# A change to a kernel

A Trainium2 kernel in Tile. Each change is traced through the code before it is run; then its result is given, and at the end why.

## The kernel

This version passes the check below. Lines that stand in the diff are not repeated here, as marked.

~~~python
from contextlib import ExitStack
import concourse.bass as bass
import concourse.tile as tile
from concourse import mybir
from concourse.masks import make_identity
from concourse._compat import with_exitstack
F32 = mybir.dt.float32
I32 = mybir.dt.int32
AF = mybir.ActivationFunctionType
ALU = mybir.AluOpType
AX = mybir.AxisListType
PSUM = bass.MemoryType.PSUM
P = 128
NEG = -1.0e30
EPS = 1e-5
@with_exitstack
def kernel_body(ctx: ExitStack, tc: tile.TileContext, a: dict, out: bass.AP):
    nc = tc.nc
    NB, S, D = a["x"].shape
    assert S == P
    T = NB * S
    KD = D // P
    H, HD = 16, 16
    HH = H // KD
    VW = HD + 2
    GB = 4
    NG = NB // GB
    GT = GB * S
    E0, F0 = a["L0_ffn_W2"].shape[0], a["L0_ffn_W2"].shape[1]
# ... lines 30 to 37 stand in the diff
    ps_t = ctx.enter_context(tc.tile_pool(name="ps_t", bufs=2, space=PSUM))
    ps_o = ctx.enter_context(tc.tile_pool(name="ps_o", bufs=2, space=PSUM))
    def psum_a(name):
        return ps_a.tile([P, 2, 512], F32, tag="a", name=name)
    def psum_t(name):
        return ps_t.tile([P, 512], F32, tag="t", name=name)
# ... lines 44 to 83 stand in the diff
        load_w("L1_ffn_router_w", E1, nc.gpsimd),
    ]
    router_b = load_row("L1_ffn_router_b", E1, nc.gpsimd)
# ... lines 87 to 94 stand in the diff
    nc.gpsimd.memset(expo, -0.5)
    causal = const.tile([P, P], F32, name="causal")
    nc.gpsimd.memset(causal, 0.0)
    nc.gpsimd.affine_select(
        out=causal, in_=causal, compare_op=ALU.is_ge, fill=NEG,
        base=0, pattern=[[-1, P]], channel_multiplier=1,
    )
    heads = const.tile([P, HH], F32, name="heads")
    nc.gpsimd.memset(heads, 1.0)
    nc.gpsimd.affine_select(
        out=heads, in_=heads, compare_op=ALU.is_ge, fill=0.0,
        base=0, pattern=[[-HD, HH]], channel_multiplier=1,
    )
    nc.gpsimd.affine_select(
        out=heads, in_=heads, compare_op=ALU.is_ge, fill=0.0,
        base=HD - 1, pattern=[[HD, HH]], channel_multiplier=-1,
    )
    rank = const.tile([P, E0], F32, name="rank")
    nc.gpsimd.iota(
# ... lines 114 to 126 stand in the diff
            nc.vector.bn_stats(st[:, i, :], x_sb[:, g * GB + i, :])
            nc.vector.bn_aggr(mv[:, i, :], st[:, i, :])
        rstd = small.tile([P, GB], F32, tag="rstd", name=f"rstd_{name}")
        nc.gpsimd.tensor_scalar(rstd, mv[:, :, 1], EPS, None, ALU.add)
        nc.gpsimd.tensor_tensor(rstd, rstd, expo, ALU.pow)
# ... lines 132 to 138 stand in the diff
                    ALU.subtract, ALU.mult,
                )
                for k in range(KD):
                    c = k * 2 + j
                    nc.tensor.transpose(
                        pt[:, c * P : (c + 1) * P], xn[:, k * P : (k + 1) * P], ident
                    )
            nc.scalar.copy(
# ... lines 147 to 153 stand in the diff
            groups = {}
            def prepare(g):
                n = f"{layer}_{g}"
                cT = ap.tile([P, KD, GT], F32, tag="cT", name=f"cT_{n}")
                nc.sync.dma_start(
                    cT,
                    a["ctxT"][:, g * GT : (g + 1) * GT].rearrange("(k p) t -> p k t", p=P),
                )
                if layer == 0 and g + 1 < NG:
                    load_x(g + 1)
                kT = ap.tile([P, KD, GT], F32, tag="kT", name=f"kT_{n}")
                ps = psum_a(f"psk_{n}")
                for m in range(KD):
                    for k in range(KD):
                        nc.tensor.matmul(
                            ps[:, m, :], w["Wk"][:, k, m * P : (m + 1) * P], cT[:, k, :],
                            start=(k == 0), stop=(k == KD - 1),
                        )
                for m in range(KD):
                    nc.scalar.activation(
                        kT[:, m, :], ps[:, m, :], AF.Identity, bias=w["bk"][:, m : m + 1]
                    )
                v = ap.tile([P, GB, H, VW], F32, tag="v", name=f"v_{n}")
                nc.gpsimd.memset(v[:, :, :, HD : HD + 1], 1.0)
                for i in range(GB):
                    ps = psum_o(f"psv_{n}_{i}")
                    for k in range(KD):
                        nc.tensor.matmul(
                            ps[:, :D], cT[:, k, i * P : (i + 1) * P], w["Wv"][:, k, :],
                            start=(k == 0), stop=(k == KD - 1),
                        )
                    nc.vector.tensor_tensor(
                        v[:, i, :, 0:HD],
                        ps[:, :D].rearrange("p (h d) -> p h d", d=HD),
                        w["bv"].rearrange("p (h d) -> p h d", d=HD),
                        ALU.add,
                    )
                nT = ap.tile([P, KD, GT], F32, tag="nT", name=f"nT_{n}")
                norm_T(g, nT, 0, f"q{n}")
                qT = ap.tile([P, KD, GT], F32, tag="qT", name=f"qT_{n}")
                ps = psum_a(f"psq_{n}")
                for m in range(KD):
                    for k in range(KD):
                        nc.tensor.matmul(
                            ps[:, m, :], w["Wq"][:, k, m * P : (m + 1) * P], nT[:, k, :],
                            start=(k == 0), stop=(k == KD - 1),
                        )
                for m in range(KD):
                    nc.vector.tensor_scalar(
                        qT[:, m, :], ps[:, m, :], w["bq"][:, m : m + 1], None, ALU.add
                    )
                groups[g] = (qT, kT, v)
            def scores(b, m):
# ... lines 207 to 213 stand in the diff
                    heads.unsqueeze(2).broadcast_to([P, HH, P]),
                    ALU.mult,
                )
                ps = psum_a(f"pss_{n}")
                kdf = kd.rearrange("p h k -> p (h k)")
                for j in range(2):
                    nc.tensor.matmul(
                        ps[:, j, :], qT[:, m, cols], kdf[:, j * 512 : (j + 1) * 512],
# ... lines 222 to 228 stand in the diff
                    )
                    s = p
                mx = small.tile([P, HH], F32, tag="mx", name=f"mx_{n}")
                nc.vector.tensor_reduce(mx, s, AX.X, ALU.max)
                nc.vector.tensor_tensor(
                    p, s, mx.unsqueeze(2).broadcast_to([P, HH, P]), ALU.subtract
                )
                scale = QK_SCALE if layer == 0 else qscale[:, b : b + 1]
                nc.scalar.activation(p, p, AF.Exp, scale=scale)
                return p
            av = {}
            def values(b, m, p):
                n = f"{layer}_{b}_{m}"
                v = groups[b // GB][2]
                if m == 0:
                    av[b] = psum_o(f"pso_{n}")
                o = av[b]
                for j in range(2):
# ... lines 247 to 253 stand in the diff
                        nc.tensor.matmul(
                            o[:, h * VW : h * VW + HD + 1],
                            pT[:, i * P : (i + 1) * P],
                            v[:, b % GB, h, 0 : HD + 1],
                            start=True, stop=True,
                        )
            def finish(b):
                n = f"{layer}_{b}"
                o = av.pop(b)[:, : H * VW].rearrange("p (h d) -> p h d", d=VW)
                rs = small.tile([P, H], F32, tag="rs", name=f"rs_{n}")
                nc.vector.reciprocal(rs, o[:, :, HD])
                osb = ap.tile([P, H, HD], F32, tag="osb", name=f"osb_{n}")
                nc.vector.tensor_tensor(
                    osb, o[:, :, 0:HD], rs.unsqueeze(2).broadcast_to([P, H, HD]), ALU.mult
                )
                of = osb.rearrange("p h d -> p (h d)")
                pt = psum_t(f"ot_{n}")
                for k in range(KD):
                    nc.tensor.transpose(
                        pt[:, k * P : (k + 1) * P], of[:, k * P : (k + 1) * P], ident
                    )
                oT = ap.tile([P, D], F32, tag="oT", name=f"oT_{n}")
                nc.scalar.copy(oT, pt[:, :D])
                py = psum_o(f"py_{n}")
                for k in range(KD):
                    nc.tensor.matmul(
                        py[:, :D], oT[:, k * P : (k + 1) * P], w["Wo"][:, k, :],
                        start=(k == 0), stop=(k == KD - 1),
                    )
                y = ap.tile([P, D], F32, tag="y", name=f"y_{n}")
                nc.vector.tensor_tensor(y, py[:, :D], w["bo"], ALU.add)
                nc.vector.scalar_tensor_tensor(
# ... lines 286 to 298 stand in the diff
                src = ps[:, : GB * E].rearrange("p (b e) -> p b e", e=E)
                if layer == 0:
                    nc.vector.tensor_copy(dst, src)
                else:
# ... lines 303 to 308 stand in the diff
                todo.setdefault(u, []).append((fn, args))
            prepare(0)
            u = 0
            while u < len(units) or todo:
                if u < len(units):
                    b, m = units[u]
                    if u % (GB * KD) == GB * KD - 3 and b // GB + 1 < NG:
                        prepare(b // GB + 1)
                    later(u + 1, values, b, m, scores(b, m))
                    if m == KD - 1:
                        later(u + 2, finish, b)
                        if b % GB == GB - 1:
                            later(u + 4, route, b // GB)
# ... lines 322 to 340 stand in the diff
            if i == 0:
                cur = tmp("rest")
                nc.vector.scalar_tensor_tensor(cur, hot, NEG, sc, ALU.mult, ALU.add)
        return found
    def combine(cg, found, gates, layer, E, name):
        shape = [P, NB, E]
        (h1, _), (h2, _) = found
        for h, gate in zip((h1, h2), gates):
# ... lines 349 to 359 stand in the diff
    nc.vector.tensor_tensor(lg0, lg0, mx0.unsqueeze(2).broadcast_to(shape0), ALU.subtract)
    nc.scalar.activation(lg0, lg0, AF.Exp)
    sm0 = small.tile([P, NB], F32, name="sm0", bufs=1)
    nc.vector.tensor_reduce(sm0, lg0, AX.X, ALU.add)
    nc.vector.reciprocal(sm0, sm0)
    nc.vector.tensor_tensor(lg0, lg0, sm0.unsqueeze(2).broadcast_to(shape0), ALU.mult)
    found0 = top2(lg0, E0, "r0")
    combine(cg0, found0, [m for _, m in found0], 0, E0, "r0")
    with tc.tile_pool(name="f0", bufs=3) as fp:
        def up0(e, tb, w1, nch):
            hT = fp.tile([P, 2, GT], F32, tag="hT", name=f"h0_{e}_{tb}")
            for c in range(nch):
                ps = psum_a(f"pu0_{e}_{tb}_{c}")
                for j in range(2):
                    col = (j * nch + c) * P
                    for k in range(KD):
                        nc.tensor.matmul(
                            ps[:, j, :], w1[:, k, col : col + P],
                            xnT[:, k, tb * GT : (tb + 1) * GT],
                            start=(k == 0), stop=(k == KD - 1),
                        )
                sg = fp.tile([P, GT], F32, tag="sg", name=f"sg_{e}_{tb}_{c}")
                nc.scalar.activation(sg, ps[:, 1, :], AF.Silu)
                nc.vector.tensor_tensor(hT[:, c, :], ps[:, 0, :], sg, ALU.mult)
            return hT
        def down0(e, tb, hT, w2, nch):
            for i in range(0, GB, 2):
                po = psum_o(f"po0_{e}_{tb}_{i}")
                for j in range(2):
                    for c in range(nch):
                        nc.tensor.matmul(
                            po[:, j * D : (j + 1) * D],
                            hT[:, c, (i + j) * P : (i + j + 1) * P],
                            w2[:, c, :],
                            start=(c == 0), stop=(c == nch - 1),
                        )
                for j in range(2):
                    t = tb * GB + i + j
                    gate = tgf[:, 0:1] if e < 0 else cg0[:, t, e : e + 1]
                    nc.vector.scalar_tensor_tensor(
                        x_sb[:, t, :], po[:, j * D : (j + 1) * D], gate, x_sb[:, t, :],
                        ALU.mult, ALU.add,
                    )
        pending = None
        for e in range(-1, E0):
            if e < 0:
                w1, w2, nch = ws1, ws2, 2
            else:
                w1 = w0p.tile([P, KD, 2 * F0], F32, tag="w1", name=f"w01_{e}")
                nc.sync.dma_start(w1, a["L0_ffn_W1"][e].rearrange("(k p) f -> p k f", p=P))
                w2 = w0p.tile([P, 1, D], F32, tag="w2", name=f"w02_{e}")
                nc.sync.dma_start(w2[:, 0, :], a["L0_ffn_W2"][e])
                nch = 1
            for tb in range(NG):
                hT = up0(e, tb, w1, nch)
                if pending is not None:
# ... lines 416 to 507 stand in the diff
    a = {k: v for k, v in n.items() if k not in ("ctx_1024", "mask_BxS_ik0")}
    d = n["x"].shape[-1]
    a["ctxT"] = n["ctx_1024"].reshape(-1, d).T
    a["mask"] = n["mask_BxS_ik0"].T
    for layer in range(2):
        for s in ("q", "k"):
            a[f"L{layer}_xattn_b{s}"] = n[f"L{layer}_xattn_b{s}"].reshape(-1, P).T
    for s in ("q", "k", "v", "o"):
        a[f"L1_xattn_W{s}"] = n[f"L1_xattn_W{s}"].T
    a["L0_ffn_Wg"] = n["L0_ffn_Wg"].T
    a["L1_ffn_b1"] = n["L1_ffn_b1"].reshape(-1, P).T
    return {k: np.ascontiguousarray(v) for k, v in a.items()}
def kernel(**inputs):
    import numpy as _np
    import concourse.bacc as _bacc
    import concourse.tile as _tile
    from concourse import mybir as _mybir
    from concourse.bass_utils import run_bass_kernel_spmd as _run
    nc = _bacc.Bacc("TRN2", target_bir_lowering=False, num_devices=1)
    shape = tuple(inputs["x"].shape)
    arrays, args = {}, {}
    for name, v in _laid_out(inputs).items():
        arrays[f"in_{name}_dram"] = v
        args[name] = nc.dram_tensor(
            f"in_{name}_dram", v.shape, _mybir.dt.from_np(v.dtype), kind="ExternalInput"
        ).ap()
    out = nc.dram_tensor(
        "out_0_dram", shape, _mybir.dt.from_np(_np.dtype("float32")), kind="ExternalOutput"
    ).ap()
    with _tile.TileContext(nc) as tc:
        kernel_body(tc, args, out)
    r = _run(nc, [arrays], core_ids=[0])
    return r.results[0]["out_0_dram"]
~~~

## The check

Each version is built for the chip and then run in the instruction-level simulator with its race detector on. The run must end, and the outputs must be finite and agree with the reference within bounds. A version can fail by a data race, a semaphore race, a deadlock, NaN or inf, wrong values, a read of memory that it has not written, or a refusal by the build. The simulator fills memory that was never written with NaN and refuses most reads of bytes that still belong to an earlier tile. Tile gives a tile its slot at its first write; tiles of one tag take their slots in the order in which the code first writes them, while other ready work may be reordered; a deadlock over slots is found when the kernel is built.

## Change 1, to the kernel above

~~~diff
--- before.py
+++ after.py
@@ -30,8 +30,11 @@
     E1, F1 = a["L1_ffn_W1"].shape[0], a["L1_ffn_W1"].shape[2]
     FC1 = F1 // P
     QK_SCALE = 0.25
+    NT1 = 2 * T // P + E1 - 1
+    RW = D + 4
     const = ctx.enter_context(tc.tile_pool(name="const", bufs=1))
     res = ctx.enter_context(tc.tile_pool(name="res", bufs=1))
+    x0p = ExitStack()
     wp = ctx.enter_context(tc.tile_pool(name="wp", bufs=1))
     small = ctx.enter_context(tc.tile_pool(name="small", bufs=3))
     ps_a = ctx.enter_context(tc.tile_pool(name="ps_a", bufs=2, space=PSUM))
@@ -44,40 +47,39 @@
     def psum_o(name):
         return ps_o.tile([P, 512], F32, tag="o", name=name)
     x_sb = res.tile([P, NB, D], F32, name="x_sb")
-    xnT = res.tile([P, KD, T], F32, name="xnT")
+    xnp = x0p.enter_context(tc.tile_pool(name="xnp", bufs=1))
+    xnT = xnp.tile([P, KD, T], F32, name="xnT")
     def load_x(g):
         nc.sync.dma_start(
             x_sb[:, g * GB : (g + 1) * GB, :],
             a["x"][g * GB : (g + 1) * GB].rearrange("b p d -> p b d"),
         )
-    def load_cols(name, shape, engine):
-        t = const.tile(shape, a[name].dtype, name=f"c_{name}")
+    def load_cols(name, shape, engine, pool=None):
+        t = (pool or const).tile(shape, a[name].dtype, name=f"c_{name}")
         engine.dma_start(t, a[name])
         return t
-    def load_row(name, n, engine):
-        t = const.tile([P, n], F32, name=f"r_{name}")
+    def load_row(name, n, engine, pool=None):
+        t = (pool or const).tile([P, n], F32, name=f"r_{name}")
         engine.dma_start(t, a[name].rearrange("(o n) -> o n", o=1).broadcast_to([P, n]))
         return t
-    def load_w(name, n, engine):
-        t = wp.tile([P, KD, n], F32, name=f"w_{name}")
+    def load_w(name, n, engine, pool=None):
+        t = (pool or wp).tile([P, KD, n], F32, name=f"w_{name}")
         engine.dma_start(t, a[name].rearrange("(k p) n -> p k n", p=P))
         return t
     load_x(0)
-    attn_w = []
-    for layer in range(2):
-        eng = nc.scalar if layer == 0 else nc.gpsimd
+    def load_attn(layer, eng, pool):
         pre = f"L{layer}_xattn_"
         w = {}
         for s in ("k", "q", "v", "o"):
-            w["W" + s] = load_w(pre + "W" + s, D, eng)
+            w["W" + s] = load_w(pre + "W" + s, D, eng, pool)
             if s in ("k", "q"):
-                w["b" + s] = load_cols(pre + "b" + s, [P, KD], eng)
+                w["b" + s] = load_cols(pre + "b" + s, [P, KD], eng, pool)
             else:
-                w["b" + s] = load_row(pre + "b" + s, D, eng)
-        attn_w.append(w)
-        if layer == 0:
-            gx = load_row("g_xattn", 2, eng)
-            gf = load_row("g_ffn", 2, eng)
+                w["b" + s] = load_row(pre + "b" + s, D, eng, pool)
+        return w
+    attn_w = [load_attn(0, nc.scalar, xnp)]
+    gx = load_row("g_xattn", 2, nc.scalar)
+    gf = load_row("g_ffn", 2, nc.scalar)
     mask_i = load_cols("mask", [P, NB], nc.gpsimd)
     router_w = [
         load_w("L0_ffn_Wg", E0, nc.gpsimd),
@@ -87,8 +89,8 @@
     b1_sb = load_cols("L1_ffn_b1", [P, E1 * FC1], nc.gpsimd)
     b2_sb = const.tile([E1, D], F32, name="b2_sb")
     nc.gpsimd.dma_start(b2_sb, a["L1_ffn_b2"])
-    ws1 = load_w("L0_ffn_Ws1", 2 * D, nc.gpsimd)
-    ws2 = load_w("L0_ffn_Ws2", D, nc.gpsimd)
+    ws1 = load_w("L0_ffn_Ws1", 2 * D, nc.gpsimd, xnp)
+    ws2 = load_w("L0_ffn_Ws2", D, nc.gpsimd, xnp)
     ident = const.tile([P, P], F32, name="ident")
     make_identity(nc, ident)
     expo = const.tile([P, GB], F32, name="expo")
@@ -114,13 +116,51 @@
         rank, pattern=[[-1, E0]], base=E0, channel_multiplier=0,
         allow_small_or_imprecise_dtypes=True,
     )
+    tri = const.tile([P, P], F32, name="tri")
+    nc.gpsimd.memset(tri, 1.0)
+    nc.gpsimd.affine_select(
+        out=tri, in_=tri, compare_op=ALU.is_gt, fill=0.0,
+        base=0, pattern=[[1, P]], channel_multiplier=-1,
+    )
+    ones = const.tile([P, P], F32, name="ones")
+    nc.gpsimd.memset(ones, 1.0)
+    pidx = const.tile([P, 1], F32, name="pidx")
+    nc.gpsimd.iota(
+        pidx, pattern=[[0, 1]], base=0, channel_multiplier=1,
+        allow_small_or_imprecise_dtypes=True,
+    )
+    spare = const.tile([P, 1], I32, name="spare")
+    nc.gpsimd.iota(spare, pattern=[[0, 1]], base=T, channel_multiplier=1)
+    tokid = const.tile([P, NB], I32, name="tokid")
+    nc.gpsimd.iota(tokid, pattern=[[S, NB]], base=0, channel_multiplier=1)
+    eidx = const.tile([P, E1], F32, name="eidx")
+    nc.gpsimd.iota(
+        eidx, pattern=[[1, E1]], base=0, channel_multiplier=0,
+        allow_small_or_imprecise_dtypes=True,
+    )
+    ebase = const.tile([P, E1], F32, name="ebase")
+    nc.gpsimd.iota(
+        ebase, pattern=[[T, E1]], base=0, channel_multiplier=0,
+        allow_small_or_imprecise_dtypes=True,
+    )
+    iidx = const.tile([P, NT1], F32, name="iidx")
+    nc.gpsimd.iota(
+        iidx, pattern=[[1, NT1]], base=0, channel_multiplier=0,
+        allow_small_or_imprecise_dtypes=True,
+    )
+    low = const.tile([P, E1, E1], F32, name="low")
+    nc.gpsimd.memset(low, 1.0)
+    nc.gpsimd.affine_select(
+        out=low, in_=low, compare_op=ALU.is_ge, fill=0.0,
+        base=0, pattern=[[1, E1], [-1, E1]], channel_multiplier=0,
+    )
     tgx = const.tile([P, 2], F32, name="tgx")
     nc.scalar.activation(tgx, gx, AF.Tanh)
     tgf = const.tile([P, 2], F32, name="tgf")
     nc.scalar.activation(tgf, gf, AF.Tanh)
     qscale = const.tile([P, NB], F32, name="qscale")
     nc.vector.tensor_scalar(qscale, mask_i, 0.0, QK_SCALE, ALU.not_equal, ALU.mult)
-    def norm_T(g, dst, off, name):
+    def norm_T(g, dst, off, name, rows=None):
         st = small.tile([P, GB, 6], F32, tag="st", name=f"st_{name}")
         mv = small.tile([P, GB, 2], F32, tag="mv", name=f"mv_{name}")
         for i in range(GB):
@@ -132,7 +172,10 @@
         for i in range(0, GB, 2):
             pt = psum_t(f"nt_{name}_{i}")
             for j in range(2):
-                xn = small.tile([P, D], F32, tag="xn", name=f"xn_{name}_{i + j}")
+                if rows is None:
+                    xn = small.tile([P, D], F32, tag="xn", name=f"xn_{name}_{i + j}")
+                else:
+                    xn = rows[:, i + j, :D]
                 nc.vector.tensor_scalar(
                     xn, x_sb[:, g * GB + i + j, :],
                     mv[:, i + j, 0:1], rstd[:, i + j : i + j + 1],
@@ -147,7 +190,7 @@
                 dst[:, :, off + i * P : off + (i + 2) * P],
                 pt.rearrange("p (k t) -> p k t", k=KD),
             )
-    def attention(layer, logits, E):
+    def attention(layer, logits, E, dispatch=None):
         w = attn_w[layer]
         rw = router_w[layer]
         with tc.tile_pool(name=f"at{layer}", bufs=2) as ap:
@@ -207,7 +250,7 @@
                 n = f"{layer}_{b}_{m}"
                 qT, kT, _ = groups[b // GB]
                 cols = slice((b % GB) * P, (b % GB + 1) * P)
-                kd = ap.tile([P, HH, P], F32, tag="kd", name=f"kd_{n}", bufs=3)
+                kd = ap.tile([P, HH, P], F32, tag="kd", name=f"kd_{n}", bufs=3 - layer)
                 nc.gpsimd.tensor_tensor(
                     kd,
                     kT[:, m, cols].unsqueeze(1).broadcast_to([P, HH, P]),
@@ -222,7 +265,7 @@
                         start=True, stop=True,
                     )
                 s = ps.rearrange("p j (h k) -> p (j h) k", k=P)
-                p = ap.tile([P, HH, P], F32, tag="p", name=f"p_{n}", bufs=4)
+                p = ap.tile([P, HH, P], F32, tag="p", name=f"p_{n}", bufs=4 - layer)
                 if layer == 0:
                     nc.vector.tensor_tensor(
                         p, s, causal.unsqueeze(1).broadcast_to([P, HH, P]), ALU.add
@@ -247,7 +290,7 @@
                     pt = psum_t(f"pt_{n}_{j}")
                     for i in range(4):
                         nc.tensor.transpose(pt[:, i * P : (i + 1) * P], p[:, j * 4 + i, :], ident)
-                    pT = ap.tile([P, 512], F32, tag="pT", name=f"pT_{n}_{j}", bufs=4)
+                    pT = ap.tile([P, 512], F32, tag="pT", name=f"pT_{n}_{j}", bufs=4 - layer)
                     nc.scalar.copy(pT, pt)
                     for i in range(4):
                         h = m * HH + j * 4 + i
@@ -286,13 +329,19 @@
                     x_sb[:, b, :], y, tgx[:, layer : layer + 1], x_sb[:, b, :], ALU.mult, ALU.add
                 )
             def route(g):
-                norm_T(g, xnT, g * GT, f"f{layer}_{g}")
+                rows = None
+                if dispatch is None:
+                    xnT_g, t0 = xnT, g * GT
+                else:
+                    rows = rowp.tile([P, GB, RW], F32, tag="rows", name=f"rows_{g}")
+                    xnT_g, t0 = ap.tile([P, KD, GT], F32, tag="nT", name=f"xg_{g}"), 0
+                norm_T(g, xnT_g, t0, f"f{layer}_{g}", rows)
                 ps = psum_o(f"pr_{layer}_{g}")
                 for i in range(GB):
-                    t = g * GT + i * P
+                    t = t0 + i * P
                     for k in range(KD):
                         nc.tensor.matmul(
-                            ps[:, i * E : (i + 1) * E], xnT[:, k, t : t + P], rw[:, k, :],
+                            ps[:, i * E : (i + 1) * E], xnT_g[:, k, t : t + P], rw[:, k, :],
                             start=(k == 0), stop=(k == KD - 1),
                         )
                 dst = logits[:, g * GB : (g + 1) * GB, :]
@@ -303,6 +352,8 @@
                     nc.vector.tensor_tensor(
                         dst, src, router_b.unsqueeze(1).broadcast_to([P, GB, E]), ALU.add
                     )
+                if dispatch is not None:
+                    dispatch(g, dst, rows)
             units = [(b, m) for b in range(NB) for m in range(KD)]
             todo = {}
             def later(u, fn, *args):
@@ -322,19 +373,19 @@
                 for fn, args in todo.pop(u, []):
                     fn(*args)
                 u += 1
-    def top2(sc, E, name):
-        shape = [P, NB, E]
+    def top2(sc, E, name, nb=NB):
+        shape = [P, nb, E]
         def tmp(tag, shp=shape):
             return small.tile(shp, F32, tag=f"{tag}{len(shp)}", name=f"{tag}_{name}", bufs=2)
         rk = rank[:, E0 - E :].unsqueeze(1).broadcast_to(shape)
         cur, found = sc, []
         for i in range(2):
-            m = tmp(f"m{i}", [P, NB])
+            m = tmp(f"m{i}", [P, nb])
             nc.vector.tensor_reduce(m, cur, AX.X, ALU.max)
             hot = tmp(f"hot{i}")
             nc.vector.tensor_tensor(hot, cur, m.unsqueeze(2).broadcast_to(shape), ALU.is_equal)
             nc.vector.tensor_tensor(hot, hot, rk, ALU.mult)
-            first = tmp("first", [P, NB])
+            first = tmp("first", [P, nb])
             nc.vector.tensor_reduce(first, hot, AX.X, ALU.max)
             nc.vector.tensor_tensor(hot, hot, first.unsqueeze(2).broadcast_to(shape), ALU.is_equal)
             found.append((hot, m))
@@ -349,11 +400,28 @@
             nc.vector.tensor_tensor(h, h, gate.unsqueeze(2).broadcast_to(shape), ALU.mult)
         nc.vector.tensor_tensor(h1, h1, h2, ALU.add)
         nc.vector.tensor_scalar(cg, h1, tgf[:, layer : layer + 1], None, ALU.mult)
-    w0p = ctx.enter_context(tc.tile_pool(name="w0p", bufs=4))
-    w1p = ctx.enter_context(tc.tile_pool(name="w1p", bufs=2))
-    lg0 = res.tile([P, NB, E0], F32, name="lg0")
+    w0p = x0p.enter_context(tc.tile_pool(name="w0p", bufs=4))
+    lg0 = xnp.tile([P, NB, E0], F32, name="lg0")
     attention(0, lg0, E0)
-    cg0 = res.tile([P, NB, E0], F32, name="cg0")
+    xs = tc.dram_tile([E1 * T, RW], F32, name="xs")
+    zero = xnp.tile([P, RW], F32, name="zero")
+    nc.gpsimd.memset(zero, 0.0)
+    xz = xs.rearrange("(p n r) w -> n p r w", p=P, n=4)
+    for i in range(4):
+        nc.sync.dma_start(xz[i], zero.unsqueeze(1).broadcast_to([P, E1 * T // P // 4, RW]))
+    w1p = ctx.enter_context(tc.tile_pool(name="w1p", bufs=1, side="right"))
+    wa1p = ExitStack()
+    attn_w.append(
+        load_attn(1, nc.gpsimd, wa1p.enter_context(tc.tile_pool(name="wa1", bufs=1, side="right")))
+    )
+    WE = KD * F1
+    w1_sb = w1p.tile([P, E1 * WE], F32, name="w1_sb")
+    for e in range(E1):
+        nc.sync.dma_start(
+            w1_sb[:, e * WE : (e + 1) * WE].rearrange("p (k f) -> p k f", k=KD),
+            a["L1_ffn_W1"][e].rearrange("(k p) f -> p k f", p=P),
+        )
+    cg0 = xnp.tile([P, NB, E0], F32, name="cg0")
     shape0 = [P, NB, E0]
     mx0 = small.tile([P, NB], F32, name="mx0", bufs=1)
     nc.vector.tensor_reduce(mx0, lg0, AX.X, ALU.max)
@@ -416,92 +484,238 @@
                     down0(*pending)
                 pending = (e, tb, hT, w2, nch)
         down0(*pending)
+    x0p.close()
+    xacc = tc.dram_tile([T + P, D], F32, name="xacc")
+    rowp = wa1p.enter_context(tc.tile_pool(name="rowp", bufs=2))
+    cnt = res.tile([P, NB + 1, E1], F32, name="cnt")
+    nc.vector.memset(cnt[:, 0, :], 0.0)
+    cg1 = res.tile([P, NB, E1], F32, name="cg1")
     lg1 = res.tile([P, NB, E1], F32, name="lg1")
-    attention(1, lg1, E1)
-    cg1 = res.tile([P, NB, E1], F32, name="cg1")
-    found1 = top2(lg1, E1, "r1")
-    (_, s1), (_, s2) = found1
-    ex = small.tile([P, NB], F32, name="ex1", bufs=1)
-    nc.vector.tensor_tensor(ex, s2, s1, ALU.subtract)
-    nc.scalar.activation(ex, ex, AF.Exp)
-    g1 = small.tile([P, NB], F32, name="g11", bufs=1)
-    nc.vector.tensor_scalar(g1, ex, 1.0, None, ALU.add)
-    nc.vector.reciprocal(g1, g1)
-    nc.vector.tensor_tensor(ex, ex, g1, ALU.mult)
-    combine(cg1, found1, [g1, ex], 1, E1, "r1")
-    with tc.tile_pool(name="f1", bufs=2) as fp:
-        def up1(e, tb, w1):
-            hT = fp.tile([P, FC1, GT], F32, tag="hT", name=f"h1_{e}_{tb}")
-            for f in range(0, FC1, 2):
-                ps = psum_a(f"pu1_{e}_{tb}_{f}")
-                for j in range(2):
-                    for k in range(KD):
-                        nc.tensor.matmul(
-                            ps[:, j, :], w1[:, k, (f + j) * P : (f + j + 1) * P],
-                            xnT[:, k, tb * GT : (tb + 1) * GT],
-                            start=(k == 0), stop=(k == KD - 1),
-                        )
-                bias = b1_sb[:, e * FC1 + f : e * FC1 + f + 2]
-                nc.scalar.activation(hT[:, f, :], ps[:, 0, :], AF.Relu, bias=bias[:, 0:1])
-                nc.vector.tensor_scalar(
-                    hT[:, f + 1, :], ps[:, 1, :], bias[:, 1:2], 0.0, ALU.add, ALU.max
-                )
-            return hT
-        def down1(e, tb, hT, w2):
-            for i in range(0, GB, 2):
-                po = psum_o(f"po1_{e}_{tb}_{i}")
-                for j in range(2):
-                    for c in range(FC1):
-                        nc.tensor.matmul(
-                            po[:, j * D : (j + 1) * D],
-                            hT[:, c, (i + j) * P : (i + j + 1) * P],
-                            w2[:, c, :],
-                            start=(c == 0), stop=(c == FC1 - 1),
-                        )
-                for j in range(2):
-                    t = tb * GB + i + j
-                    nc.vector.scalar_tensor_tensor(
-                        x_sb[:, t, :], po[:, j * D : (j + 1) * D], cg1[:, t, e : e + 1],
-                        x_sb[:, t, :], ALU.mult, ALU.add,
-                    )
-            if e == E1 - 1:
-                nc.sync.dma_start(
-                    out[tb * GB : (tb + 1) * GB].rearrange("b p d -> p b d"),
-                    x_sb[:, tb * GB : (tb + 1) * GB, :],
-                )
-        def output_bias(g):
-            pt = psum_t(f"ct_{g}")
-            for i in range(GB):
-                nc.tensor.transpose(pt[:E1, i * P : (i + 1) * P], cg1[:, g * GB + i, :], ident)
-            cT = fp.tile([E1, GT], F32, tag="cgT", name=f"cgT_{g}")
-            nc.scalar.copy(cT, pt[:E1, :])
-            for i in range(0, GB, 2):
-                po = psum_o(f"pb_{g}_{i}")
-                for j in range(2):
-                    nc.tensor.matmul(
-                        po[:, j * D : (j + 1) * D],
-                        cT[:, (i + j) * P : (i + j + 1) * P], b2_sb,
-                        start=True, stop=True,
-                    )
-                nc.vector.tensor_tensor(
-                    x_sb[:, g * GB + i : g * GB + i + 2, :],
-                    po.rearrange("p (j d) -> p j d", d=D),
-                    x_sb[:, g * GB + i : g * GB + i + 2, :], ALU.add,
-                )
-        pending = None
-        for e in range(E1):
-            w1 = w1p.tile([P, KD, F1], F32, tag="w1", name=f"w11_{e}")
-            nc.sync.dma_start(w1, a["L1_ffn_W1"][e].rearrange("(k p) f -> p k f", p=P))
-            w2 = w1p.tile([P, FC1, D], F32, tag="w2", name=f"w12_{e}")
-            nc.sync.dma_start(w2, a["L1_ffn_W2"][e].rearrange("(c p) d -> p c d", p=P))
-            for tb in range(NG):
-                hT = up1(e, tb, w1)
-                if pending is not None:
-                    down1(*pending)
-                if e == 1:
-                    output_bias(tb)
-                pending = (e, tb, hT, w2)
-        down1(*pending)
+    def send(g, sc, rows):
+        shape = [P, GB, E1]
+        bc = lambda t: t.unsqueeze(2).broadcast_to(shape)
+        row = lambda t: t.unsqueeze(1).broadcast_to(shape)
+        def tmp(tag, shp, dt=F32):
+            return small.tile(shp, dt, tag=tag, name=f"{tag}_{g}", bufs=2)
+        (h1, s1), (h2, s2) = top2(sc, E1, f"r1_{g}", GB)
+        ex = tmp("ex", [P, GB])
+        nc.vector.tensor_tensor(ex, s2, s1, ALU.subtract)
+        nc.scalar.activation(ex, ex, AF.Exp)
+        g1 = tmp("g1", [P, GB])
+        nc.vector.tensor_scalar(g1, ex, 1.0, None, ALU.add)
+        nc.vector.reciprocal(g1, g1)
+        nc.vector.tensor_scalar(g1, g1, tgf[:, 1:2], None, ALU.mult)
+        nc.vector.tensor_copy(rows[:, :, D + 2], g1)
+        nc.vector.tensor_tensor(rows[:, :, D + 3], ex, g1, ALU.mult)
+        nc.vector.tensor_copy(rows[:, :, D].bitcast(I32), tokid[:, g * GB : (g + 1) * GB])
+        m = tmp("m", shape)
+        nc.vector.tensor_tensor(m, h1, h2, ALU.add)
+        ps = psum_o(f"rank_{g}")
+        n = GB * E1
+        mf = m.rearrange("p b e -> p (b e)")
+        nc.tensor.matmul(ps[:, :n], tri, mf, start=True, stop=True)
+        nc.tensor.matmul(ps[:, n : 2 * n], ones, mf, start=True, stop=True)
+        for i in range(GB):
+            b = g * GB + i
+            nc.vector.tensor_tensor(
+                cnt[:, b + 1, :], cnt[:, b, :], ps[:, n + i * E1 : n + (i + 1) * E1], ALU.add
+            )
+        at = tmp("at", shape)
+        nc.vector.tensor_tensor(
+            at, ps[:, :n].rearrange("p (b e) -> p b e", e=E1),
+            cnt[:, g * GB : (g + 1) * GB, :], ALU.add,
+        )
+        nc.vector.tensor_tensor(at, at, row(ebase), ALU.add)
+        pick = tmp("pick", shape)
+        to = tmp("to", [P, 2, GB])
+        for c, h in enumerate((h1, h2)):
+            nc.vector.tensor_tensor(pick, at, h, ALU.mult)
+            nc.vector.tensor_reduce(to[:, c, :], pick, AX.X, ALU.add)
+        toi = tmp("toi", [P, 2, GB], I32)
+        nc.vector.tensor_copy(toi, to)
+        nc.vector.tensor_tensor(pick, h1, row(eidx), ALU.mult)
+        nc.vector.tensor_reduce(rows[:, :, D + 1], pick, AX.X, ALU.add)
+        for i in range(GB):
+            for c in range(2):
+                ins = nc.gpsimd.indirect_dma_start(
+                    out=xs, out_offset=bass.IndirectOffsetOnAxis(ap=toi[:, c, i : i + 1], axis=0),
+                    in_=rows[:, i, :], in_offset=None,
+                )
+                tc.declare_no_dep(ins.ins, group="sent", reason="rows are distinct")
+                tc.add_to_no_dep_group("sent", ins.ins)
+        nc.vector.tensor_tensor(h1, h1, bc(rows[:, :, D + 2]), ALU.mult)
+        nc.vector.tensor_tensor(h2, h2, bc(rows[:, :, D + 3]), ALU.mult)
+        nc.vector.tensor_tensor(cg1[:, g * GB : (g + 1) * GB, :], h1, h2, ALU.add)
+    attention(1, lg1, E1, send)
+    wa1p.close()
+    nE = cnt[:, NB, :]
+    fp = ctx.enter_context(tc.tile_pool(name="f1", bufs=2))
+    w2p = ctx.enter_context(tc.tile_pool(name="w2p", bufs=1, side="right"))
+    w2_sb = []
+    for c in range(FC1):
+        t = w2p.tile([P, E1, D], F32, name=f"w2_sb{c}")
+        nc.sync.dma_start(t, a["L1_ffn_W2"][:, c * P : (c + 1) * P, :].rearrange("e p d -> p e d"))
+        w2_sb.append(t.rearrange("p e d -> p (e d)"))
+    shape = [P, NT1, E1]
+    full = fp.tile([P, E1], F32, name="full", bufs=1)
+    fulli = fp.tile([P, E1], I32, name="fulli", bufs=1)
+    nc.vector.tensor_scalar(full, nE, float(P - 1), None, ALU.add)
+    nc.vector.tensor_copy(fulli, full)
+    nc.vector.tensor_scalar(fulli, fulli, 7, None, ALU.arith_shift_right)
+    nc.vector.tensor_copy(full, fulli)
+    lo = fp.tile([P, E1, E1], F32, name="lo", bufs=1)
+    nc.vector.tensor_tensor(lo, low, full.unsqueeze(1).broadcast_to([P, E1, E1]), ALU.mult)
+    end = fp.tile([P, E1], F32, name="end", bufs=1)
+    nc.vector.tensor_reduce(end, lo, AX.X, ALU.add)
+    hot = fp.tile([P, NT1, E1], F32, name="hot", bufs=1)
+    big = fp.tile([P, NT1, E1], F32, name="big", bufs=1)
+    et = fp.tile([P, NT1], F32, name="et", bufs=1)
+    bi = lambda t: t.unsqueeze(2).broadcast_to(shape)
+    be = lambda t: t.unsqueeze(1).broadcast_to(shape)
+    nc.vector.tensor_tensor(big, bi(iidx), be(end), ALU.is_ge)
+    nc.vector.tensor_reduce(et, big, AX.X, ALU.add)
+    nc.vector.tensor_scalar(et, et, float(E1 - 1), None, ALU.min)
+    nc.vector.tensor_tensor(hot, bi(et), be(eidx), ALU.is_equal)
+    st = fp.tile([P, E1], F32, name="st128", bufs=1)
+    nc.vector.tensor_tensor(st, end, full, ALU.subtract)
+    nc.vector.tensor_scalar(st, st, float(P), None, ALU.mult)
+    ra = fp.tile([P, E1], F32, name="ra", bufs=1)
+    nc.vector.tensor_tensor(ra, ebase, st, ALU.subtract)
+    rl = fp.tile([P, E1], F32, name="rl", bufs=1)
+    nc.vector.tensor_tensor(rl, nE, st, ALU.add)
+    i128 = fp.tile([P, NT1], F32, name="i128", bufs=1)
+    nc.vector.tensor_scalar(i128, iidx, float(P), None, ALU.mult)
+    frow = fp.tile([P, NT1], F32, name="frow", bufs=1)
+    nc.vector.tensor_tensor(big, hot, be(ra), ALU.mult)
+    nc.vector.tensor_reduce(frow, big, AX.X, ALU.add)
+    nc.vector.tensor_tensor(frow, frow, i128, ALU.add)
+    nc.vector.tensor_scalar(frow, frow, float(E1 * T - P), None, ALU.min)
+    frow_i = fp.tile([P, NT1], I32, name="frow_i", bufs=1)
+    nc.vector.tensor_copy(frow_i, frow)
+    ecol_i = fp.tile([P, NT1], I32, name="ecol_i", bufs=1)
+    nc.vector.tensor_scalar(ecol_i, et, float(WE), None, ALU.mult)
+    lim = fp.tile([P, NT1], F32, name="lim", bufs=1)
+    nc.vector.tensor_tensor(big, hot, be(rl), ALU.mult)
+    nc.vector.tensor_reduce(lim, big, AX.X, ALU.add)
+    nc.vector.tensor_tensor(lim, lim, i128, ALU.subtract)
+    valid = fp.tile([P, NT1], I32, name="valid", bufs=1)
+    nc.vector.tensor_scalar(valid, lim, pidx, None, ALU.is_gt)
+    bT = fp.tile([P, FC1, NT1], F32, name="bT", bufs=1)
+    b1v = b1_sb.rearrange("p (e c) -> p c e", c=FC1)
+    for c in range(FC1):
+        big = fp.tile([P, NT1, E1], F32, tag="bb", name=f"bb_{c}")
+        nc.vector.tensor_tensor(big, hot, be(b1v[:, c, :]), ALU.mult)
+        nc.vector.tensor_reduce(bT[:, c, :], big, AX.X, ALU.add)
+    for g in range(NG):
+        pt = psum_t(f"ct_{g}")
+        for i in range(GB):
+            nc.tensor.transpose(pt[:E1, i * P : (i + 1) * P], cg1[:, g * GB + i, :], ident)
+        cT = fp.tile([E1, GT], F32, tag="cgT", name=f"cgT_{g}")
+        nc.scalar.copy(cT, pt[:E1, :])
+        for i in range(0, GB, 2):
+            po = psum_o(f"pb_{g}_{i}")
+            for j in range(2):
+                nc.tensor.matmul(
+                    po[:, j * D : (j + 1) * D],
+                    cT[:, (i + j) * P : (i + j + 1) * P], b2_sb,
+                    start=True, stop=True,
+                )
+            nc.vector.tensor_tensor(
+                x_sb[:, g * GB + i : g * GB + i + 2, :],
+                po.rearrange("p (j d) -> p j d", d=D),
+                x_sb[:, g * GB + i : g * GB + i + 2, :], ALU.add,
+            )
+        nc.scalar.dma_start(
+            xacc[g * GT : (g + 1) * GT, :].rearrange("(b p) d -> p b d", p=P),
+            x_sb[:, g * GB : (g + 1) * GB, :],
+        )
+    BECAUSE = "made on the chip from counts, and held to the table's ends there"
+    def fetch(i):
+        at = nc.values_load(
+            frow_i[0:1, i : i + 1], engines=[mybir.EngineType.SP],
+            min_val=0, max_val=E1 * T - P, skip_runtime_bounds_check_because=BECAUSE,
+        )
+        xg = fp.tile([P, RW], F32, tag="xg", name=f"xg_{i}", bufs=4)
+        nc.sync.dma_start(xg, xs[bass.ds(at, P), :])
+        return xg
+    def up1(i, xg):
+        ids = fp.tile([P, 1], I32, tag="ids", name=f"ids_{i}", bufs=4)
+        nc.vector.tensor_copy(ids, spare)
+        nc.vector.copy_predicated(ids, valid[:, i : i + 1], xg[:, D : D + 1].bitcast(I32))
+        first = fp.tile([P, 1], I32, tag="first", name=f"first_{i}", bufs=4)
+        nc.vector.tensor_scalar(first, xg[:, D + 1 : D + 2], et[:, i : i + 1], None, ALU.is_equal)
+        nc.vector.copy_predicated(
+            xg[:, D + 3 : D + 4], first, xg[:, D + 2 : D + 3]
+        )
+        pt = psum_t(f"xt_{i}")
+        for k in range(KD):
+            nc.tensor.transpose(pt[:, k * P : (k + 1) * P], xg[:, k * P : (k + 1) * P], ident)
+        xT = fp.tile([P, D], F32, tag="xT", name=f"xT_{i}")
+        nc.vector.tensor_copy(xT, pt[:, :D])
+        at = nc.values_load(
+            ecol_i[0:1, i : i + 1], engines=[mybir.EngineType.PE],
+            min_val=0, max_val=(E1 - 1) * WE, skip_runtime_bounds_check_because=BECAUSE,
+        )
+        ps = psum_a(f"pu1_{i}")
+        for k in range(KD):
+            for j in range(2):
+                nc.tensor.matmul(
+                    ps[:, j, :], xT[:, k * P : (k + 1) * P],
+                    w1_sb[:, bass.ds(at + (k * F1 + j * 512), 512)],
+                    start=(k == 0), stop=(k == KD - 1),
+                )
+        h = fp.tile([P, F1], F32, tag="h", name=f"h_{i}")
+        nc.scalar.copy(h[:, :512], ps[:, 0, :])
+        nc.vector.tensor_copy(h[:, 512:], ps[:, 1, :])
+        return i, xg, ids, h
+    def turn1(i, xg, ids, h):
+        hT = fp.tile([P, FC1, P], F32, tag="hT", name=f"hT_{i}")
+        for j in range(0, FC1, 4):
+            pt = psum_t(f"ht_{i}_{j}")
+            for c in range(4):
+                nc.tensor.transpose(
+                    pt[:, c * P : (c + 1) * P], h[:, (j + c) * P : (j + c + 1) * P], ident
+                )
+            for c in range(4):
+                bias = bT[:, j + c, i : i + 1]
+                if c % 2 == 0:
+                    nc.scalar.activation(
+                        hT[:, j + c, :], pt[:, c * P : (c + 1) * P], AF.Relu, bias=bias
+                    )
+                else:
+                    nc.vector.tensor_scalar(
+                        hT[:, j + c, :], pt[:, c * P : (c + 1) * P], bias, 0.0, ALU.add, ALU.max
+                    )
+        return i, xg, ids, hT
+    def down1(i, xg, ids, hT):
+        at = nc.values_load(
+            ecol_i[0:1, i : i + 1], engines=[mybir.EngineType.PE],
+            min_val=0, max_val=(E1 - 1) * WE, skip_runtime_bounds_check_because=BECAUSE,
+        )
+        e256 = nc.snap(at >> 3)
+        po = psum_o(f"po1_{i}")
+        for c in range(FC1):
+            nc.tensor.matmul(
+                po[:, :D], hT[:, c, :], w2_sb[c][:, bass.ds(e256, D)],
+                start=(c == 0), stop=(c == FC1 - 1),
+            )
+        y = fp.tile([P, D], F32, tag="y", name=f"y_{i}")
+        nc.scalar.activation(y, po[:, :D], AF.Copy, scale=xg[:, D + 3 : D + 4])
+        nc.gpsimd.indirect_dma_start(
+            out=xacc, out_offset=bass.IndirectOffsetOnAxis(ap=ids, axis=0),
+            in_=y, in_offset=None, compute_op=ALU.add,
+        )
+    got = [fetch(0), fetch(1)]
+    ups, turned = None, None
+    for i in range(NT1 + 2):
+        if i + 2 < NT1:
+            got.append(fetch(i + 2))
+        u = up1(i, got.pop(0)) if i < NT1 else None
+        t = turn1(*ups) if ups is not None else None
+        if turned is not None:
+            down1(*turned)
+        ups, turned = u, t
+    nc.sync.dma_start(out.rearrange("b p d -> (b p) d"), xacc[:T, :])
 def _laid_out(i):
     import numpy as np
     n = {k: np.asarray(v) for k, v in i.items()}
~~~

### Trace

1. Hunks in order.
- Adds `NT1`, `RW = D + 4`, stack `x0p`.
- `xnT`, layer-0 attention weights, `ws1`, `ws2` move to pool `xnp`.
- New constants `tri`, `ones`, `pidx`, `spare`, `tokid`, `eidx`, `ebase`, `iidx`, `low`.
- `norm_T` may write `xn` into `rows[:, i + j, :D]`.
- Tags `kd`, `p`, `pT` lose one slot in layer 1.
- `route` takes a `rows` tile and a second user of tag `nT`, then calls `dispatch`.
- `top2` gains `nb`.
- DRAM `xs` is zeroed; `w1_sb` holds all of W1; pools `w1p`, `wa1` on the right side.
- The dense layer-1 FFN is replaced by `send`, index tables, `fetch`/`up1`/`turn1`/`down1`, DRAM `xacc`, and one final DMA to `out`.

2. Shapes. H·HD = 256; `pt` holds `k * 2 + j` blocks in 512 columns, so KD = 2, D = 256, HH = 8, RW = 260. `h[:, :512]` and `h[:, 512:]` each take one 512-wide bank, so F1 = 1024, FC1 = 8, WE = 2048. `at >> 3` turns e·2048 into e·256 = e·D, the column of expert e in `w2_sb[c]`. NB and E1 are not printed, so the SBUF total cannot be formed: `w1_sb` and the `w2_sb` set take 8 KiB per expert each per partition.

3. Slots in attention. `p` of unit u is written in trip u and read by `values` in trip u+1, after `scores(u+1)`: two live, three slots. `kd` is read within its own `scores`; `pT` within its own j. Tag `nT` (2 slots): `prepare(g+1)` at u = 8g+5 uses its tile up in the Wq matmuls; `route(g)` at u = 8g+11 uses `xg_g` up in the router matmuls. Each holder's last read stands before the next-but-one write, so no slot cycle forms. Tag `o` in `route(0)`, trip 11: `values(5, 0)`, queued in trip 10, and `route(0)`, queued in trip 7, both run; `route` first. `av[4]` was opened in trip 9 and closed by `finish(4)`, queued at u = 9 for trip 11, after `route`. So `av[4]` holds one slot; `pr_1_0` takes the other and is freed by the bias add; `rank_0` follows it and is freed by the `at` add. Both need one slot only.

4. `send`. Columns of `rows`: 0..255 by `norm_T`, D by the `tokid` copy, D+1 by the reduce, D+2 and D+3 by the gate lines; all 260 are written before the scatter. `tri[p, f]` = 1 where f − p > 0, so `tri.T @ mf` counts earlier tokens of the batch. The second matmul shares the bank with `start=True`; the Trainium skill, "PSUM — Partial Sum Buffer", says that clears bits and not data, and nothing accumulates afterwards. `at` = rank + `cnt[:, b]` + e·T, with rank + count < T, so destination rows are distinct across i, c and g; the `declare_no_dep` reason holds by arithmetic. `xz` covers E1·T rows through p × 4 × r.

5. Index tables. `full` = (nE + 127) >> 7; `end` is the inclusive sum through `low`. Sum of ceilings ≤ 2T/128 + E1 − 1 = NT1. For tile i, `et` counts ends ≤ i, capped at E1−1; `frow` = e·T + (i − start)·128, capped at E1·T − 128; `lim` = nE − (i − start)·128; `valid` = lim > p. Trailing tiles get lim ≤ 0, so every `ids` entry stays `spare` = T + p. Within one tile the ids are distinct: valid ones below T, the rest T + p.

6. `xacc` writers. It has T + P rows. The only plain write is `xacc[g * GT : (g + 1) * GT, :]` for g < NG, rows 0..T−1. Do rows T..T+127 get a value? No line writes them. `down1` scatters with `compute_op=ALU.add`, and the Trainium skill, "DMA: Bandwidth & Descriptors", says an accumulating DMA reads its destination before writing it. Any tile with an invalid row therefore reads never-written DRAM. Is this certain? NT1·128 = 2T + (E1−1)·128 slots against 2T valid rows, so invalid rows exist for every input with E1 > 1. The sum NaN + 0 lands back in rows ≥ T; `out` takes `xacc[:T, :]` only, so the output stays finite. It remains a read of memory never written, with NaN on the way, late in the run. The scatters carry no `declare_no_dep`, so their write-after-write on `xacc` stays tracked.

7. Pipeline slots. Tag `xg` has 4 slots. Before trip 0: 0, 1. Trip 0 adds 2, trip 1 adds 3, trip 2 adds 4 before `down1(0)`, which reads `xg[:, D + 3 : D + 4]` of tile 0. Five are live in code order. Does that deadlock? `fetch(4)` waits on SP for `down1(0)`'s activation, which needs PE matmuls on `hT_0`, `w2_sb`, `ecol_i`; none depends on `fetch(4)`, whose first reader is `up1(4)` in trip 4. It stalls and resolves. `h`, `hT` (2 slots): `h_i` written in trip i, read in i+1; `hT_i` written in i+1, read in i+2. `ids` has 4 for a life of 3. In `turn1` ScalarE and VectorE read one `pt` bank; both address the same tile, which Tile serializes.

8. Operands. `arith_shift_right` acts int32 to int32. `copy_predicated` inputs all start at partition 0, masks are I32. The matmuls' dynamic slices sit on the moving operand. `tensor_scalar(first, ...)` and `ecol_i` cast fp32 to I32 on values far below 2^24. The token ids sit as subnormal bit patterns in an F32 tile and move only by DMA and I32 views. On register pressure from NT1 × 3 unrolled `values_load` calls the Trainium skill does not say. `nc.snap(at >> 3)` is called on `nc`, not on an engine; its acceptance is builder behaviour.

9. Pools. `xnp` and `w0p` open after the `ctx` pools and close at `x0p.close()`, after `f0`. Right side: `w1p`, `wa1`, and `w2p` after `wa1p.close()`; `rowp` opens left after `x0p.close()`; `wa1p.close()` frees `rowp` then `wa1`. Nesting holds per side. `top2` tags `m02`, `hot03` are shared across sizes and sized to the maximum.

10. Weighing. Routing arithmetic, slots and ordering close. One fault is certain on every schedule: the accumulate into `xacc` rows T..T+127, which no line writes. A build refusal for space or registers would come earlier but is only possible, since the sums cannot be formed. The NaN never reaches `out`, so a pass remains open if the destination read of an accumulating DMA goes unflagged. The forecast is a read of unwritten memory at the first `down1` with an invalid row, with NaN on the way as the next reading.

Verdict before the run: it reads memory that it has not written, or goes out of bounds (chance of passing: 35 in 100).

### Result

The version passed the check.

## Why change 1 passed

A near version produced NaN or inf:

~~~text
NonfiniteError: xs_3411 has 22100 nan elements, 66.40625%
~~~

From that version to this one:

~~~diff
--- before.py
+++ after.py
@@ -402,6 +402,12 @@
         nc.vector.tensor_scalar(cg, h1, tgf[:, layer : layer + 1], None, ALU.mult)
     w0p = x0p.enter_context(tc.tile_pool(name="w0p", bufs=4))
-    lg0 = res.tile([P, NB, E0], F32, name="lg0")
+    lg0 = xnp.tile([P, NB, E0], F32, name="lg0")
     attention(0, lg0, E0)
+    xs = tc.dram_tile([E1 * T, RW], F32, name="xs")
+    zero = xnp.tile([P, RW], F32, name="zero")
+    nc.gpsimd.memset(zero, 0.0)
+    xz = xs.rearrange("(p n r) w -> n p r w", p=P, n=4)
+    for i in range(4):
+        nc.sync.dma_start(xz[i], zero.unsqueeze(1).broadcast_to([P, E1 * T // P // 4, RW]))
     w1p = ctx.enter_context(tc.tile_pool(name="w1p", bufs=1, side="right"))
     wa1p = ExitStack()
@@ -416,5 +422,5 @@
             a["L1_ffn_W1"][e].rearrange("(k p) f -> p k f", p=P),
         )
-    cg0 = res.tile([P, NB, E0], F32, name="cg0")
+    cg0 = xnp.tile([P, NB, E0], F32, name="cg0")
     shape0 = [P, NB, E0]
     mx0 = small.tile([P, NB], F32, name="mx0", bufs=1)
@@ -480,7 +486,6 @@
         down0(*pending)
     x0p.close()
-    xs = tc.dram_tile([E1 * T, RW], F32, name="xs")
     xacc = tc.dram_tile([T + P, D], F32, name="xacc")
-    rowp = ctx.enter_context(tc.tile_pool(name="rowp", bufs=2))
+    rowp = wa1p.enter_context(tc.tile_pool(name="rowp", bufs=2))
     cnt = res.tile([P, NB + 1, E1], F32, name="cnt")
     nc.vector.memset(cnt[:, 0, :], 0.0)
~~~

The weakest place is `nc.sync.dma_start(xg, xs[bass.ds(at, P), :])` in `fetch`. It loads 128 rows, while `send` fills only `nE` rows per expert, so an expert's last tile can run into rows that no scatter wrote. `nc.gpsimd.memset(zero, 0.0)` and the four `dma_start(xz[i], ...)` cover all E1·T rows of `xs` first. The rule comes from the code: every row that `fetch` can reach has a writer.

A zero row has gate `xg[:, D + 3 : D + 4]` equal to 0, so `y` is 0. `valid` leaves its `ids` entry at `spare`, which is T + p.

The near version declared `xs` without the zeroing, and its message fits one fetch window. 128 × 260 = 33280 elements, 22100 / 33280 = 66.40625%, and 22100 / 260 = 85 unwritten rows beside 43 written ones. The message names `xs_3411` but no instruction; the load in `fetch` is the only line that reads `xs`, and the diff leaves it unchanged.

The passing version does accumulate onto unwritten `xacc` rows T..T+127. The Trainium skill, "DMA: Bandwidth & Descriptors", says that such a DMA reads its destination. The run did not flag this, and `out` takes only `xacc[:T, :]`, so whatever those rows hold is dropped. Behaviour on a chip: not run.

The trace in hindsight. Step 6 found a real fact and step 10 overrated it: "One fault is certain on every schedule: the accumulate into `xacc` rows T..T+127". The unwritten rows were certain; a failure from them was not. Step 10 left open whether the destination read inside an accumulating DMA is flagged, yet forecast the failure. The check's text lists a read of unwritten memory among the failures, but what it says of the simulator is a NaN fill for unwritten memory and a refusal for bytes of an earlier tile, so the questions were whether the accumulate's destination read is flagged and where that NaN travels. Step 6 had already answered the second: "`out` takes `xacc[:T, :]` only". No other printed line loads rows T and above.

Step 4 noted that "`xz` covers E1·T rows" but never tied this to the 128-row load in `fetch`. Step 10 therefore did not name the riskiest new read or the lines that close it. The counts in steps 2, 3, 5 and 7 recount correctly.

To carry over. When a change gathers fixed 128-row windows from a DRAM table filled by data-dependent scatters, check that every row a window can reach has a writer. For spare rows of an F32 DRAM tile that only receive accumulates, follow whether any load or output takes them before calling a failure.
